# A change to a kernel

A Trainium2 kernel in Tile for eight cores. Each change is traced through the code before it is run; then its result is given, and at the end why.

## The inputs

From the reference program:

~~~python
kernel_name = 'mk_conv_preact_d2_conv_nchw256_7c378b'
~~~

The reference program's inputs, by name, type and shape, before any split over the cores:

~~~text
x: bfloat16 [2, 256, 64, 64]
L0_conv_gamma: bfloat16 [256]
L0_conv_beta: bfloat16 [256]
L0_conv_W_in: bfloat16 [1024, 256]
L0_conv_conv_w: bfloat16 [512, 1, 4]
L0_conv_conv_b: bfloat16 [512]
L0_conv_W_xp: bfloat16 [48, 512]
L0_conv_W_dt: bfloat16 [512, 16]
L0_conv_b_dt: bfloat16 [512]
L0_conv_A_log: bfloat16 [512, 16]
L0_conv_D: bfloat16 [512]
L0_conv_W_out: bfloat16 [256, 512]
L0_conv_W1: bfloat16 [1024, 256]
L0_conv_b1: bfloat16 [1024]
L0_conv_W2: bfloat16 [256, 1024]
L0_conv_b2: bfloat16 [256]
L1_conv_qkv_w: bfloat16 [768, 256]
L1_conv_qkv_b: bfloat16 [768]
~~~

## The kernel

This version passes the check below. Parts that the changes do not touch are left out, as marked.

~~~python
from concourse import mybir
import concourse.bass as bass
F32 = mybir.dt.float32
BF = mybir.dt.bfloat16
ALU = mybir.AluOpType
AF = mybir.ActivationFunctionType
AX = mybir.AxisListType
G8 = [list(range(8))]
SC = 32 ** -0.5
ENGS = (mybir.EngineType.PE, mybir.EngineType.Activation, mybir.EngineType.DVE)
ET = mybir.EngineType
THR = (50.0 * 32 ** 0.5) ** 2
LNEXP = "natural_log_exp_and_others"
def input_shard_spec():
    return {"L0_conv_A_log": (("core_a", "core_b", "hbm"), None)}
def kernel(tc, ins, outs):
# ... lines 17 to 19 left out
    W = {k[8:]: v for k, v in ins.items() if k != "x"}
    psp = nc.sync.partition_id()
    pdve = nc.vector.partition_id()
    from contextlib import ExitStack
    es = ExitStack()
    with es:
        cp = es.enter_context(tc.sbuf_pool(name="const", bufs=1))
        wk = es.enter_context(tc.sbuf_pool(name="work", bufs=1))
        dp = es.enter_context(tc.tile_pool(name="dram", bufs=2, space=bass.MemoryType.DRAM))
        misc = es.enter_context(tc.psum_pool(name="misc", bufs=2))
        yps = es.enter_context(tc.psum_pool(name="yps", bufs=1))
        sps = es.enter_context(tc.psum_pool(name="sps", bufs=2))
        pvp = es.enter_context(tc.psum_pool(name="pvp", bufs=1))
        def mp():
            return misc.tile([128, 512], F32, name="mp", tag="mp")
# ... lines 35 to 37 left out
        with nc.allow_non_contiguous_dma(reason="small"):
            def xload(b):
                xb = x[b].rearrange("(ct p) t -> p ct t", p=128)
                nc.sync.dma_start(out=xs[b][:, :, 0, 3:131], in_=xb[:, :, bass.ds(psp * 128, 128)])
                nc.sync.dma_start(out=xs[b][:, :, 0, 0:3], in_=xb[:, :, bass.ds((psp * 128 + 4093) % 4096, 3)])
                for s in range(1, 4):
                    nc.sync.dma_start(out=xs[b][:, :, s, :], in_=xb[:, :, bass.ds(psp * 128 + (1024 * s - 3), 131)])
            xload(0)
            win_n = wk.tile([128, 4, 256], BF, name="win_n", tag="dtb", bufs=5)
            nc.scalar.dma_start(out=win_n[:], in_=W["W_in"][0:512].rearrange("(p b) c -> p b c", b=4))
            cw_n = cp.tile([128, 4, 4], BF, name="cw_n")
            nc.scalar.dma_start(out=cw_n[:], in_=W["conv_w"].rearrange("(p b) o k -> p b (o k)", b=4))
            wz_n = wk.tile([128, 4, 256], BF, name="wz_n", tag="dtb", bufs=5)
            nc.scalar.dma_start(out=wz_n[:], in_=W["W_in"][512:1024].rearrange("(p b) c -> p b c", b=4))
            wxp_n = wk.tile([48, 512], BF, name="wxp_n", tag="xy")
            nc.scalar.dma_start(out=wxp_n[:], in_=W["W_xp"][:, :])
            xload(1)
            wdt_n = cp.tile([128, 4, 16], BF, name="wdt_n")
            nc.sync.dma_start(out=wdt_n[:], in_=W["W_dt"].rearrange("(p b) r -> p b r", b=4))
            al16 = cp.tile([16, 8, 8], BF, name="al16")
            nc.sync.dma_start(out=al16[:], in_=W["A_log"].rearrange("(a b) (h n) -> a (b h) n", b=4, n=8))
            vecs = cp.tile([128, 3, 4], BF, name="vecs")
            for j, nm in enumerate(("conv_b", "b_dt", "D")):
                nc.sync.dma_start(out=vecs[:, j, :], in_=W[nm].rearrange("(p b) -> p b", b=4))
# ... lines 62 to 73 stand in the diff
            nc.sync.dma_start(out=wq_n[:], in_=W["qkv_w"].rearrange("(z h) c -> z h c", z=3)[:, bass.ds(psp * 32, 32), :])
            bq_n = cp.tile([1, 3, 32], BF, name="bq_n")
            nc.sync.dma_start(out=bq_n[:], in_=W["qkv_b"].rearrange("(o z h) -> o z h", o=1, z=3)[:, :, bass.ds(psp * 32, 32)])
        ident = cp.tile([128, 128], BF, name="ident")
        nc.gpsimd.memset(ident[:], 1.0)
        nc.gpsimd.affine_select(out=ident[:], in_=ident[:], compare_op=ALU.is_equal, fill=0.0, base=0, pattern=[[-1, 128]], channel_multiplier=1)
        ones256 = cp.tile([128, 128], BF, name="ones256")
        nc.gpsimd.memset(ones256[:], 1.0 / 256.0)
# ... lines 82 to 99 left out
        nc.gpsimd.tensor_copy(rep16[:], ident[0:16, 0:16].unsqueeze(1).to_broadcast([16, 8, 16]))
        sel = cp.tile([128, 4, 64], BF, name="sel")
        nc.gpsimd.memset(sel[:], 0.0)
        i2 = wk.tile([128, 2, 256], BF, name="i2", tag="hid")
        nc.gpsimd.memset(i2[:], 0.0)
        for ct in range(2):
            nc.gpsimd.tensor_copy(i2[:, ct, 128 * ct:128 * ct + 128], ident[:])
        brow = cp.tile([1, 3, 128], BF, name="brow")
        nc.gpsimd.memset(brow[:], 0.0)
        for h in range(2):
# ... lines 110 to 116 stand in the diff
        sta = cp.tile([128, 8, 8], F32, name="sta")
        for b in range(2):
            for ct in range(2):
                b6 = wk.tile([128, 6], F32, name="b6", tag="b6", bufs=4)
                nc.vector.bn_stats(out=b6[:], in_=xs[b][:, ct, :, 3:131])
                nc.vector.bn_aggr(out=st[:, 2 * b + ct, :], in_=b6[:])
        nc.vector.tensor_copy(stf[:, :, 0], st[:, :, 0])
        nc.vector.tensor_mul(stf[:, :, 1], st[:, :, 0], st[:, :, 0])
        nc.vector.tensor_add(stf[:, :, 1], stf[:, :, 1], st[:, :, 1])
# ... lines 126 to 131 stand in the diff
        for j in range(16):
            e = nc.gpsimd if j % 3 == 2 else nc.vector
            e.tensor_scalar(diag[:, j, :], ident[:], cwf[:, j:j + 1], None, ALU.mult)
        wtap = cp.tile([128, 2, 4, 512], BF, name="wtap")
        wzT = cp.tile([128, 2, 4, 128], BF, name="wzT")
        for b4 in range(4):
            ps = sps.tile([128, 1024], F32, name="sp", tag="sp")
            for ct in range(2):
                nc.tensor.matmul(ps[:, 512 * ct:512 * ct + 512], win_n[:, b4, ct * 128:ct * 128 + 128], diag[:, 4 * b4:4 * b4 + 4, :], start=True, stop=True)
            nc.vector.tensor_copy(wtap[:, 0, b4, :], ps[:, 0:512])
            nc.scalar.copy(wtap[:, 1, b4, :], ps[:, 512:1024])
        for ct in range(2):
            ps = mp()
            for b4 in range(4):
                nc.tensor.matmul(ps[:, b4 * 128:b4 * 128 + 128], wz_n[:, b4, ct * 128:ct * 128 + 128], ident[:], start=True, stop=True)
            nc.scalar.copy(wzT[:, ct].rearrange("p b q -> p (b q)"), ps[:])
        wxT = cp.tile([128, 4, 48], BF, name="wxT")
        ps = mp()
        psv = ps[:, 0:192].rearrange("p (b o) -> p b o", b=4)
        wxv = wxp_n[:].rearrange("o (p b) -> o b p", b=4)
        for b4 in range(4):
            nc.tensor.matmul(psv[:, b4, :], wxv[:, b4, :], ident[0:48, 0:48], start=True, stop=True)
        nc.scalar.copy(wxT[:], psv)
        wBC = cp.tile([128, 4, 32, 16], BF, name="wBC")
        nc.gpsimd.tensor_copy(wBC[:], wxT[:, :, 16:48].unsqueeze(3).to_broadcast([128, 4, 32, 16]))
        wdT = cp.tile([16, 4, 128], BF, name="wdT")
        ps = mp()
# ... lines 159 to 164 stand in the diff
        nc.vector.tensor_copy(gbf[:], gb[:])
        def gn(avg, k, nm):
            v = cp.tile([128, k], F32, name=nm + "v")
            r = cp.tile([128, k], F32, name=nm + "r")
            nmr = cp.tile([128, k], F32, name=nm + "n")
            m = avg[:, :, 0]
            nc.vector.tensor_mul(v[:], m, m)
            nc.vector.tensor_sub(v[:], avg[:, :, 1], v[:])
            nc.scalar.activation(v[:], v[:], AF.Ln, bias=eps[:])
            nc.scalar.activation(r[:], v[:], AF.Exp, scale=-0.5)
            nc.vector.scalar_tensor_tensor(nmr[:], m, -1.0, r[:], ALU.mult, ALU.mult)
            return r, nmr
        sred = cp.tile([128, 8], F32, name="sred")
        nc.vector.tensor_reduce(sred[:], sta[:].rearrange("p r f -> p f r"), axis=AX.X, op=ALU.add)
        ps = mp()
        nc.tensor.matmul(ps[:, 0:8], gmat[:].rearrange("p g e -> p (g e)"), sred[:], start=True, stop=True)
        avg1 = cp.tile([128, 4, 2], F32, name="avg1")
        nc.vector.tensor_scalar(avg1[:].rearrange("p a b -> p (a b)"), ps[:, 0:8], 0.125, None, ALU.mult)
        r1, nmr1 = gn(avg1, 4, "g1")
# ... lines 184 to 189 stand in the diff
                xf = xs[b][:, ct].rearrange("p s i -> p (s i)")
                k = 2 * b + ct
                nc.vector.tensor_scalar(xg[:, ct, :], xf, r1[:, k:k + 1], nmr1[:, k:k + 1], ALU.mult, ALU.add)
                nc.scalar.activation(sq[:, ct, :], xf, AF.Square, bias=nmr1[:, k:k + 1], scale=r1[:, k:k + 1])
            yn = cp.tile([128, 2, 4, 131], BF, name=f"yn{b}", tag="yn0" if b == 0 else "vt1")
            d["yn"] = yn
            ynf = yn[:].rearrange("p c s i -> p c (s i)")
            for h in range(2):
                sl = slice(262 * h, 262 * h + 262)
                pp = sps.tile([128, 1024], F32, name="sp", tag="sp")
                pm, pe = pp[:, 0:262], pp[:, 512:774]
                for ct in range(2):
                    nc.tensor.matmul(pm, ones256[:], xg[:, ct, sl], start=ct == 0, stop=ct == 1)
                for ct in range(2):
                    nc.tensor.matmul(pe, ones256[:], sq[:, ct, sl], start=ct == 0, stop=ct == 1)
                va = wk.tile([128, 262], F32, name="va", tag="hc", bufs=2)
                rs = wk.tile([128, 262], F32, name="rs", tag="hc", bufs=2)
                xc = wk.tile([128, 2, 262], F32, name="xc", tag="h", bufs=3)
                nc.scalar.activation(va[:], pm, AF.Square)
                for ct in range(2):
                    nc.vector.tensor_sub(xc[:, ct], xg[:, ct, sl], pm)
                nc.vector.tensor_sub(va[:], pe, va[:])
                nc.scalar.activation(va[:], va[:], AF.Ln, bias=eps[:])
                nc.scalar.activation(rs[:], va[:], AF.Exp, scale=-0.5)
                nc.vector.tensor_mul(xc[:], xc[:], rs[:].unsqueeze(1).to_broadcast([128, 2, 262]))
                for ct in range(2):
                    nc.vector.tensor_scalar(ynf[:, ct, sl], xc[:, ct], gbf[:, 0, ct:ct + 1], gbf[:, 1, ct:ct + 1], ALU.mult, ALU.add)
                if h == 0:
                    nc.vector.tensor_scalar(yn[:, :, 0, 0:3], yn[:, :, 0, 0:3], mk[:, bass.ds(pdve, 1)], None, ALU.mult)
        def uz(b):
            d = st_b[b]
            if b == 0:
                d["u"] = cp.tile([128, 4, 4, 128], BF, name="u0")[:]
                d["sz"] = cp.tile([128, 4, 4, 128], BF, name="sz0")[:]
# ... lines 224 to 242 stand in the diff
            ps = sps.tile([128, 1024], F32, name="sp", tag="sp")
            for b2 in range(2):
                b4 = 2 * pr + b2
                pv = ps[:, 512 * b2:512 * b2 + 512].rearrange("p (s i) -> p s i", s=4)
# ... lines 247 to 286 stand in the diff
            dtx = dp.tile([16, 8, 8, 128], BF, name="dtx", tag="dtx", bufs=2)
            bcr = wk.tile([128, 8, 4, 128], BF, name="bcr", tag="bcr", bufs=2)
            with tc.collective(replica_groups=G8, shared_outs=[dtx[:], bcr[:]], sems=2, stream=f"b{b}") as cc:
                i1 = cc.remote_dma_broadcast_einops(dtx[:], d["dd"][:, s], remote_sem=cc.sems[0], rearrange="R (S a) j i -> S a j R i")
                cc.wait_inc(cc.sems[0], i1, acquire=[dtx[:]])
                i2_ = cc.remote_dma_broadcast_einops(bcr[:], d["bct"][:, s].rearrange("p c i -> p (c i)"), remote_sem=cc.sems[1], repeat="R p f -> S p R f", strict_dest=False)
                cc.wait_inc(cc.sems[1], i2_, acquire=[bcr[:]])
            for b4 in range(4):
                t = wk.tile([128, 2, 1024], BF, name="dtb", tag="dtb", bufs=5)
                nc.sync.dma_start(out=t[:].rearrange("p j t -> p (j t)"), in_=dtx[:, 2 * b4:2 * b4 + 2].rearrange("a j r i -> a (j r i)").unsqueeze(0).to_broadcast([8, 16, 2048]))
                d["dtb", 4 * s + b4] = t
            d["bcr", s] = bcr
        def A(b, k, nh):
            d = st_b[b]
            da = wk.tile([128, 1024], F32, name="da", tag="da", bufs=3)
            nc.scalar.activation(da[:], d["dtb", k][:, 0, :], AF.Exp, scale=aneg[:, 2 * (k % 4) + nh:2 * (k % 4) + nh + 1])
            d["da", k, nh] = da
        def Bm(b, k, pool=False):
            d = st_b[b]
            h = wk.tile([128, 2, 1024], BF, name="h", tag="h", bufs=3)
            bcr, dtb = d["bcr", k // 4], d["dtb", k]
            if pool:
                for nh in range(2):
                    e = nc.gpsimd if nh else nc.vector
                    e.tensor_mul(h[:, nh].rearrange("p (r i) -> p r i", r=8), dtb[:, 1, :].rearrange("p (r i) -> p r i", r=8), bcr[:, :, nh, :])
            else:
                nc.vector.tensor_mul(h[:].rearrange("p h (r i) -> p h r i", r=8),
                                     dtb[:, 1, :].rearrange("p (r i) -> p r i", r=8).unsqueeze(1).to_broadcast([128, 2, 8, 128]),
# ... lines 315 to 317 left out
        def Sc(b, k, nh, last=False):
            d = st_b[b]
            s, b4 = k // 4, k % 4
            h, hc = d["h", k], d["hc", k]
            init = 0.0 if s == 0 else d["carry"][:, b4, nh:nh + 1]
            nc.vector.tensor_tensor_scan(h[:, nh, :], d["da", k, nh][:], h[:, nh, :], init, ALU.mult, ALU.add)
            e = nc.vector if last else nc.gpsimd
            e.tensor_mul(hc[:, nh].rearrange("p (r i) -> p r i", r=8), h[:, nh].rearrange("p (r i) -> p r i", r=8), d["bcr", s][:, :, 2 + nh, :])
            if s < 3:
                nc.gpsimd.tensor_copy(d["carry"][:, b4, nh:nh + 1], h[:, nh, 1023:1024])
        def C(b, k):
            d = st_b[b]
# ... lines 330 to 333 left out
            for nh in range(2):
                for hf in range(2):
                    nc.tensor.matmul(yp[64 * hf:64 * hf + 64, :], sel[:, b4, :],
                                     hc[:, nh, :].rearrange("p (r i) -> p r i", r=8)[:, :, 64 * hf:64 * hf + 64],
                                     start=b4 == 0 and nh == 0, stop=b4 == 3 and nh == 1, skip_group_check=True)
        def D(b, s, eng):
            d = st_b[b]
            ys = wk.tile([128, 8, 64], BF, name="ys", tag="ys", bufs=1)
            if eng == "v":
                nc.vector.tensor_copy(ys[:].rearrange("p r i -> p (r i)"), d["yp"][:])
            else:
                nc.scalar.copy(ys[:].rearrange("p r i -> p (r i)"), d["yp"][:])
            yt = wk.tile([128, 8, 64], BF, name="yt", tag="yt", bufs=1)
            with tc.collective(replica_groups=G8, shared_outs=[yt[:]], sems=1, stream=f"b{b}") as cc:
# ... lines 348 to 401 stand in the diff
            t1 = wk.tile([128, 4, 128], BF, name="t1", tag="t1", bufs=1)
            for hf in range(2):
                nc.vector.tensor_add(t1[:, :, 64 * hf:64 * hf + 64], yt[:, 4 * hf:4 * hf + 4, :], ud[:, :, s, 64 * hf:64 * hf + 64])
            ym = wk.tile([128, 4, 128], BF, name="ym", tag="ym", bufs=1)
            nc.vector.tensor_mul(ym[:], t1[:], d["sz"][:, :, s, :])
            ps = mp()
            for ct in range(2):
                for b4 in range(4):
                    nc.tensor.matmul(ps[:, ct * 128:ct * 128 + 128], woT[:, b4, ct * 128:ct * 128 + 128], ym[:, b4, :], start=b4 == 0, stop=b4 == 3)
            d["pw"] = ps
        def P1b(b, s):
            d = st_b[b]
            ps, yn = d["pw"], d["yn"]
            y2 = wk.tile([128, 2, 128], BF, name="y2", tag="y2", bufs=2)
            xy = wk.tile([128, 2, 128], F32, name="xy", tag="xy", bufs=1)
            nc.vector.tensor_add(xy[:], ps[:, 0:256].rearrange("p (c i) -> p c i", c=2), yn[:, :, s, 3:131])
# ... lines 418 to 422 left out
        def P2a(b, g):
            d = st_b[b]
            y2, hid = d["y2"], d["hid"]
            ps = mp()
            for m in range(4):
                o = ps[:, m * 128:m * 128 + 128]
                mm = 4 * g + m
                for ct in range(2):
                    nc.tensor.matmul(o, w1T[:, ct, mm * 128:mm * 128 + 128], y2[:, ct, :], start=ct == 0, stop=False)
                nc.tensor.matmul(o, b1row[:, mm * 128:mm * 128 + 128], onerow[:], start=False, stop=True)
            nc.scalar.activation(hid[:, 4 * g:4 * g + 4, :].rearrange("p m i -> p (m i)"), ps[:], AF.Gelu)
        def P2b(b):
            d = st_b[b]
            hid = d["hid"]
            ps = mp()
            for ct in range(2):
                for m in range(8):
                    nc.tensor.matmul(ps[:, ct * 128:ct * 128 + 128], w2T[:, m, ct * 128:ct * 128 + 128], hid[:, m, :], start=m == 0, stop=m == 7)
            d["pf"] = ps
        def P3(b, s):
            d = st_b[b]
# ... lines 444 to 459 left out
        def prep(b):
            d = st_b[b]
            xa = d["xa"]
            sr = cp.tile([128, 4], F32, name="sr", tag="sr")
            x32 = xa[:].rearrange("p s r f -> p (s r) f")[:, :, 128:132]
            nc.vector.tensor_reduce(sr[:], x32.rearrange("p q f -> p f q"), axis=AX.X, op=ALU.add)
            ps = mp()
            nc.tensor.matmul(ps[:, 0:4], gmat[:].rearrange("p g e -> p (g e)"), sr[:], start=True, stop=True)
# ... lines 468 to 473 stand in the diff
            nc.vector.tensor_sub(mh[:, :, 1], m, mh[:, :, 0])
            ws = cp.tile([128, 2, 384], BF, name="ws", tag="ws")
            for ct in range(2):
                nc.vector.tensor_scalar(ws[:, ct, :], wqt[:, ct].rearrange("p z o -> p (z o)"), r[:, ct:ct + 1], None, ALU.mult)
            ps = mp()
            for z in range(3):
                for ct in range(2):
# ... lines 481 to 483 left out
            nc.vector.tensor_sub(bz[:], bqf[:], pz[:, :, 0])
# ... lines 485 to 493 left out
        def K(b, c, eng="a"):
            d = st_b[b]
            ws, xb, bz, kr = d["ws"], d["xb"], d["bz"], d["kr"]
            s, hf = c // 2, c % 2
            ps = mp()
# ... lines 499 to 501 left out
            if eng == "a":
                nc.scalar.activation(kr[:, sl], ps[:], AF.Identity, bias=bz[:, 1:2])
            else:
                nc.vector.tensor_scalar(kr[:, sl], ps[:], bz[:, 1:2], None, ALU.add)
        def Kn(b, c):
            d = st_b[b]
# ... lines 508 to 510 left out
            ps = mp()
# ... lines 512 to 514 left out
        def Q(b, s):
            d = st_b[b]
            ws, xb, bz, qr = d["ws"], d["xb"], d["bz"], d["qr"]
            ps = mp()
# ... lines 519 to 522 left out
        def Qn(b, s):
            d = st_b[b]
            for h in range(2):
# ... lines 526 to 528 left out
                ps = mp()
# ... lines 530 to 532 left out
        def X(b, s):
            d = st_b[b]
            xb, bz, xo = d["xb"], d["bz"], d["xo"]
            xp = mp()
            for h in range(2):
                for ct in range(2):
                    nc.tensor.matmul(xp[64 * h:64 * h + 32].rearrange("p (r i) -> p r i", r=4), xsel[:, ct, :], xb[s][:, 4 * h:4 * h + 4, 128 * ct:128 * ct + 128], start=ct == 0, stop=ct == 1, skip_group_check=True)
            for h in range(2):
                nc.vector.tensor_scalar(xo[64 * h:64 * h + 32, s, :], xp[64 * h:64 * h + 32, :], bz[64 * h:64 * h + 32, 2:3], None, ALU.add)
        def V(b, c):
            d = st_b[b]
            ws, xb, vt = d["ws"], d["xb"], d["vt"]
            ps = mp()
# ... lines 546 to 550 left out
        def guard(b):
            d = st_b[b]
            mx = cp.tile([128, 2], BF, name="gmx", tag="gmx")
            nc.vector.tensor_reduce(mx[:], d["ns"][:], axis=AX.X, op=ALU.max)
            ps = mp()
            for z in range(2):
                nc.tensor.matmul(ps[0:1, 128 * z:128 * z + 128], mx[:, z:z + 1], ident[:], start=True, stop=True)
            m2 = cp.tile([1, 2], F32, name="gm2", tag="gm2")
            nc.vector.tensor_reduce(m2[:], ps[0:1, 0:256].rearrange("p (z j) -> p z j", z=2), axis=AX.X, op=ALU.max)
            fl = cp.tile([1, 1], mybir.dt.int32, name="gfl", tag="gfl")
            nc.vector.tensor_scalar(fl[:], m2[:, 0:1], m2[:, 1:2], THR, ALU.mult, ALU.is_ge)
            d["fl"] = fl
        def true_max(b):
            d = st_b[b]
            qr, kr = d["qr"], d["kr"]
            for t in range(32):
                h, blk, c = t % 2, t // 8, (t // 2) % 4
                mm = wk.tile([128, 8], F32, name="mm", tag="b6", bufs=4)
                for g in range(8):
                    sp = sps.tile([128, 1024], F32, name="sp", tag="sp")
                    nc.tensor.matmul(sp[:, 0:512], qr[64 * h:64 * h + 32, blk, 128 * c:128 * c + 128], kr[64 * h:64 * h + 32, 512 * g:512 * g + 512], start=True, stop=True)
                    nc.vector.tensor_reduce(mm[:, g:g + 1], sp[:, 0:512], axis=AX.X, op=ALU.max)
                m1 = wk.tile([128, 1], F32, name="m1", tag="pst", bufs=2)
                nc.vector.tensor_reduce(m1[:], mm[:], axis=AX.X, op=ALU.max)
                hl = wk.tile([128, 34], BF, name="hl", tag="y2", bufs=2)
                nc.vector.memset(hl[:], 0.0)
                nc.vector.tensor_scalar(hl[:, 32:33], m1[:], -1.0, None, ALU.mult)
                nc.vector.scalar_tensor_tensor(hl[:, 33:34], m1[:], -1.0, hl[:, 32:33], ALU.mult, ALU.subtract)
                ps = sps.tile([128, 1024], F32, name="sp", tag="sp")
                nc.tensor.matmul(ps[64 * h:64 * h + 34, 0:128], hl[:], ident[:], start=True, stop=True)
                nc.vector.tensor_copy(qr[64 * h + 32:64 * h + 34, blk, 128 * c:128 * c + 128], ps[64 * h + 32:64 * h + 34, 0:128])
        class Att:
# ... lines 583 to 588 stand in the diff
                sp = sps.tile([128, 1024], F32, name="sp", tag="sp")
                for h in range(2):
                    nc.tensor.matmul(sp[:, 512 * h:512 * h + 512], d["kr"][64 * h:64 * h + 34, 128 * j:128 * j + 128], d["qr"][64 * h:64 * h + 34, blk, :], start=True, stop=True)
                self.sp[i] = sp
                self.ns += 1
            def E(self, sp):
                pe = wk.tile([128, 1024], BF, name="pe", tag="pe", bufs=4)
                nc.scalar.activation(pe[:], sp[:], AF.Exp, scale=SC)
                return pe
            def PV(self, j, pe, pv):
                for h in range(2):
                    nc.tensor.matmul(pv[64 * h:64 * h + 64, :], self.d["vt"][:, j, :], pe[:, 512 * h:512 * h + 512], start=j == 0, stop=j == 31, skip_group_check=True)
            def step(self):
                i = self.i
                blk, j = divmod(i, 32)
                while self.ns < min(i + 2, self.lim):
                    self.S()
                pe = self.E(self.sp.pop(i))
                if self.ns < min(i + 3, self.lim):
                    self.S()
                self.pend.append((blk, j, pe))
                hold = j < 2 and blk > 1
                if not hold:
                    for _ in range(2):
# ... lines 613 to 618 stand in the diff
                    self.pv = pvp.tile([128, 512], F32, name="pv", tag="pv")
                self.PV(j, pe, self.pv)
                if j == 31:
                    if blk == 0:
                        self.check()
                    self.norm(blk)
            def check(self):
                b, d = self.b, self.d
                flag = nc.values_load(d["fl"][0:1, 0:1], min_val=0, max_val=1, engines=ENGS)
                with tc.If(flag > 0):
                    true_max(b)
                    for j in range(32):
                        self.ns = j
                        self.S()
                        self.PV(j, self.E(self.sp.pop(j)), self.pv)
                self.ns, self.lim = 32, 128
            def norm(self, blk):
                b, d, pv = self.b, self.d, self.pv
# ... lines 637 to 639 left out
                fo = pc[0:32, :].bitcast(BF)
                nc.vector.tensor_copy(pc[:], pv[:])
                if b == 1 and blk == 3:
                    for h in range(2):
                        r = slice(64 * h + 32, 64 * h + 64)
                        nc.scalar.activation(rr[r, :], pc[r, :], AF.Ln)
                        nc.scalar.activation(rr[r, :], rr[r, :], AF.Exp, scale=-1.0)
                else:
                    nc.vector.reciprocal(rr[:], pc[:])
                for h in range(2):
# ... lines 650 to 655 stand in the diff
                    cc.wait_inc(cc.sems[0], i1, acquire=[fa[:]])
# ... lines 657 to 684 stand in the diff
            s, b4 = k // 4, k % 4
            if k < 15:
                A(0, k + 1, 0)
                A(0, k + 1, 1)
            Bm(0, k)
# ... lines 690 to 703 stand in the diff
                P2a(0, 0)
                P2a(0, 1)
            if b4 == 3 and s:
                P2b(0)
                P3(0, s - 1)
        C(0, 15)
        D(0, 3, "a")
        uz(1)
        conv(1, 0)
# ... lines 713 to 718 left out
        conv(1, 1)
        zgate(1, 0)
        zgate(1, 1)
# ... lines 722 to 726 left out
        at = Att(0)
        task = {}
        def add(i, f, *a):
            task.setdefault(i, []).append((f, a))
        def preps(b, o):
# ... lines 732 to 734 left out
                    add(o + 3 * c - 2, K, b, c + 1, "v")
            for c in range(8):
                add(o + 3 * c, Kn, b, c)
            for s in range(4):
                if s:
                    add(o + 5 * s, Q, b, s)
                add(o + 5 * s + 1, Qn, b, s)
# ... lines 742 to 750 stand in the diff
        add(9, exch, 1, 0)
        add(10, exch, 1, 1)
        o = 16
        add(o - 2, A, 1, 0, 0)
        add(o - 1, A, 1, 0, 1)
        for k in range(16):
            i = o + (11 * k) // 2
            s, b4 = k // 4, k % 4
            if k < 15:
                add(i, A, 1, k + 1, 0)
                add(i + 3, A, 1, k + 1, 1)
            add(i, Bm, 1, k, True)
            add(i, Sc, 1, k, 0)
            if b4 == 2 and s:
                add(i + 2, P1b, 1, s - 1)
            add(i + 3, Sc, 1, k, 1)
            if k:
                add(i + 3, C, 1, k - 1)
            if b4 == 0:
                if s:
                    add(i + 3, D, 1, s - 1, "v")
                if s < 2:
                    add(i + 4, exch, 1, s + 2)
            if b4 == 1 and s:
                add(i + 4, P1a, 1, s - 1)
            if b4 == 2 and s:
                add(i + 4, P2a, 1, 0)
                add(i + 4, P2a, 1, 1)
            if b4 == 3 and s:
                add(i + 1, P2b, 1)
                add(i + 4, P3, 1, s - 1)
        i = o + 88
        add(i + 3, C, 1, 15)
        add(i + 3, D, 1, 3, "v")
# ... lines 785 to 790 left out
        add(i + 22, prep, 1)
        add(i + 23, Q, 1, 0)
        add(i + 23, K, 1, 0, "v")
        add(i + 23, V, 1, 0)
        add(i + 23, K, 1, 1, "v")
        n = 0
        for i in range(128):
# ... lines 798 to 814 stand in the diff
~~~

## The check

Each version is built for the chip and then run in the instruction-level simulator with its race detector on. The run must end, and the outputs must be finite and agree with the reference within bounds. A version can fail by a data race, a semaphore race, a deadlock, NaN or inf, wrong values, a read of memory that it has not written, or a refusal by the build. The simulator fills memory that was never written with NaN and refuses most reads of bytes that still belong to an earlier tile. Tile gives a tile its slot at its first write; tiles of one tag take their slots in the order in which the code first writes them, while other ready work may be reordered; a deadlock over slots is found when the kernel is built.

## Change 1, to the kernel above

~~~diff
--- before.py
+++ after.py
@@ -62,12 +62,13 @@
             gb = cp.tile([128, 3, 2], BF, name="gb")
             for j, nm in enumerate(("gamma", "beta", "b2")):
                 nc.sync.dma_start(out=gb[:, j, :], in_=W[nm].rearrange("(ct p) -> p ct", p=128))
-            wo_n = wk.tile([128, 2, 512], BF, name="wo_n", tag="dtb", bufs=5)
+            wo_n = cp.tile([128, 2, 512], BF, name="wo_n", tag="qr0")
             nc.sync.dma_start(out=wo_n[:], in_=W["W_out"].rearrange("(ct p) d -> p ct d", p=128))
-            w1_n = wk.tile([128, 8, 256], BF, name="w1_n", tag="dtb", bufs=5)
-            nc.sync.dma_start(out=w1_n[:], in_=W["W1"].rearrange("(m p) c -> p m c", p=128))
-            w2_n = wk.tile([128, 2, 1024], BF, name="w2_n", tag="dtb", bufs=5)
-            nc.sync.dma_start(out=w2_n[:], in_=W["W2"].rearrange("(ct p) h -> p ct h", p=128))
+            w12_n = cp.tile([128, 2, 2048], BF, name="w12_n", tag="kr0")
+            w1_n = w12_n[:, 0].rearrange("p (m c) -> p m c", c=256)
+            w2_n = w12_n[:, 1].rearrange("p (k h) -> p k h", k=2)
+            nc.sync.dma_start(out=w1_n, in_=W["W1"].rearrange("(m p) c -> p m c", p=128))
+            nc.sync.dma_start(out=w2_n, in_=W["W2"].rearrange("(ct p) h -> p ct h", p=128))
             b1row = cp.tile([1, 1024], BF, name="b1row")
             nc.sync.dma_start(out=b1row[:], in_=W["b1"].rearrange("(o h) -> o h", o=1))
             wq_n = cp.tile([96, 256], BF, name="wq_n")
@@ -110,7 +111,7 @@
             nc.gpsimd.memset(brow[:, 1, 64 * h + 32:64 * h + 34], 1.0)
         wqt = cp.tile([128, 2, 3, 128], BF, name="wqt")
         nc.gpsimd.memset(wqt[:], 0.0)
-        order = es.enter_context(tc.manual_schedule(engines={ET.PE, ET.Activation, ET.DVE}))
+        order = es.enter_context(tc.manual_schedule(engines={ET.PE, ET.Activation, ET.DVE, ET.Pool}))
         nc.scalar.preload_act_table_set(LNEXP)
         st = cp.tile([128, 4, 2], F32, name="st")
         stf = cp.tile([128, 4, 2], F32, name="stf")
@@ -126,6 +127,8 @@
         with tc.collective(replica_groups=G8, shared_outs=[sta[:]], sems=1) as cc:
             inc = cc.remote_dma_broadcast_einops(sta[:], stf[:].rearrange("p a b -> p (a b)"), remote_sem=cc.sems[0], repeat="R p f -> S p R f")
             cc.wait_inc(cc.sems[0], inc, acquire=[sta[:]])
+        seln = cp.tile([128, 16], F32, name="seln")
+        nc.vector.tensor_reduce(seln[:], ident[:].rearrange("p (n a) -> p a n", a=16), axis=AX.X, op=ALU.add)
         cwf = cp.tile([128, 16], F32, name="cwf")
         nc.vector.tensor_copy(cwf[:], cw_n[:].rearrange("p b k -> p (b k)"))
         diag = wk.tile([128, 16, 128], BF, name="diag", tag="h", bufs=3)
@@ -159,6 +162,8 @@
         for b4 in range(4):
             nc.tensor.matmul(ps[0:16, b4 * 128:b4 * 128 + 128], wdt_n[:, b4, :], ident[:], start=True, stop=True)
         nc.scalar.copy(wdT[:].rearrange("r b p -> r (b p)"), ps[0:16, :])
+        for b4 in range(4):
+            nc.gpsimd.tensor_copy(sel[:, b4, 16 * b4:16 * b4 + 16], seln[:])
         vf = cp.tile([128, 3, 4], F32, name="vf")
         nc.vector.tensor_copy(vf[:], vecs[:])
         gbf = cp.tile([128, 3, 2], F32, name="gbf")
@@ -184,6 +189,8 @@
         st_b = [dict() for _ in range(2)]
         def norm_ln(b):
             d = st_b[b]
+            if b:
+                nc.scalar.preload_act_table_set(LNEXP)
             xg = wk.tile([128, 2, 524], BF, name="xg", tag="da", bufs=3)
             sq = wk.tile([128, 2, 524], BF, name="sq", tag="da", bufs=3)
             for ct in range(2):
@@ -224,19 +231,20 @@
             else:
                 t = cp.tile([128, 2, 4, 4, 128], BF, name="uz1", tag="kr1")
                 d["u"], d["sz"] = t[:, 0], t[:, 1]
-        def conv(b, pr):
+        def conv(b, pr, s0=0, n_s=4):
             d = st_b[b]
             yn, u = d["yn"], d["u"]
+            w = 128 * n_s
             ps = sps.tile([128, 1024], F32, name="sp", tag="sp")
             for b2 in range(2):
                 b4 = 2 * pr + b2
-                pv = ps[:, 512 * b2:512 * b2 + 512].rearrange("p (s i) -> p s i", s=4)
+                pv = ps[:, 512 * b2:512 * b2 + w].rearrange("p (s i) -> p s i", s=n_s)
                 n = 0
                 for ct in range(2):
                     for k in range(4):
-                        nc.tensor.matmul(pv, wtap[:, ct, b4, k * 128:k * 128 + 128], yn[:, ct, :, k:k + 128], start=n == 0, stop=n == 7)
+                        nc.tensor.matmul(pv, wtap[:, ct, b4, k * 128:k * 128 + 128], yn[:, ct, s0:s0 + n_s, k:k + 128], start=n == 0, stop=n == 7)
                         n += 1
-                nc.scalar.activation(u[:, b4], pv, AF.Silu, bias=vf[:, 0, b4:b4 + 1])
+                nc.scalar.activation(u[:, b4, s0:s0 + n_s], pv, AF.Silu, bias=vf[:, 0, b4:b4 + 1])
         def zgate(b, pr):
             d = st_b[b]
             yn, sz = d["yn"], d["sz"]
@@ -247,40 +255,45 @@
                 for ct in range(2):
                     nc.tensor.matmul(pv, wzT[:, ct, b4, :], yn[:, ct, :, 3:131], start=ct == 0, stop=ct == 1)
             nc.scalar.activation(sz[:, 2 * pr:2 * pr + 2].rearrange("p b s i -> p (b s i)"), ps[:], AF.Silu)
-        def xproj(b):
-            d = st_b[b]
-            u = d["u"]
-            ps = mp()
-            for b4 in range(4):
-                nc.tensor.matmul(ps[0:16, :], wxT[:, b4, 0:16], u[:, b4].rearrange("p s i -> p (s i)"), start=b4 == 0, stop=b4 == 3)
-            pdt = wk.tile([16, 512], BF, name="pdt", tag="t1")
-            nc.vector.tensor_copy(pdt[:], ps[0:16, :])
-            d["pdt"] = pdt
+        def pre_alloc(b):
+            d = st_b[b]
             d["dd"] = wk.tile([128, 4, 8, 128], BF, name="dd", tag="dd")
             d["bct"] = wk.tile([128, 4, 4, 128], BF, name="bct", tag="bct")
-        def dtg(b, b4):
-            d = st_b[b]
-            dd, pdt, u = d["dd"], d["pdt"], d["u"]
-            ps = mp()
-            nc.tensor.matmul(ps[:], wdT[:, b4, :], pdt[:], start=True, stop=True)
-            nc.scalar.activation(dd[:, :, 2 * b4, :], ps[:].rearrange("p (s i) -> p s i", s=4), AF.Softplus, bias=vf[:, 1, b4:b4 + 1])
-            nc.vector.tensor_mul(dd[:, :, 2 * b4 + 1, :], dd[:, :, 2 * b4, :], u[:, b4])
-        def bcg(b, j, eng):
-            d = st_b[b]
-            u, bct = d["u"], d["bct"]
+            d["carry"] = cp.tile([128, 4, 2], BF, name=f"carry{b}")
+        def xproj(b, s0=0, n_s=4):
+            d = st_b[b]
+            u, w = d["u"], 128 * n_s
             ps = mp()
             for b4 in range(4):
-                nc.tensor.matmul(ps[:], wBC[:, b4, 8 * j:8 * j + 8, :].rearrange("p n a -> p (n a)"), u[:, b4].rearrange("p s i -> p (s i)"), start=b4 == 0, stop=b4 == 3)
-            pv = ps[:].rearrange("p (s i) -> p s i", s=4)
+                nc.tensor.matmul(ps[0:16, 0:w], wxT[:, b4, 0:16], u[:, b4, s0:s0 + n_s].rearrange("p s i -> p (s i)"), start=b4 == 0, stop=b4 == 3)
+            pdt = wk.tile([16, 512], BF, name="pdt", tag="t1")
+            nc.vector.tensor_copy(pdt[:, 0:w], ps[0:16, 0:w])
+            d["pdt"] = pdt
+        def dtg(b, pr, s0=0, n_s=4):
+            d = st_b[b]
+            dd, pdt, u, w = d["dd"], d["pdt"], d["u"], 128 * n_s
+            ps = sps.tile([128, 1024], F32, name="sp", tag="sp")
+            for b2 in range(2):
+                b4 = 2 * pr + b2
+                pv = ps[:, 512 * b2:512 * b2 + w]
+                nc.tensor.matmul(pv, wdT[:, b4, :], pdt[:, 0:w], start=True, stop=True)
+                nc.scalar.activation(dd[:, s0:s0 + n_s, 2 * b4, :], pv.rearrange("p (s i) -> p s i", s=n_s), AF.Softplus, bias=vf[:, 1, b4:b4 + 1])
+                nc.vector.tensor_mul(dd[:, s0:s0 + n_s, 2 * b4 + 1, :], dd[:, s0:s0 + n_s, 2 * b4, :], u[:, b4, s0:s0 + n_s])
+        def bcg(b, j, eng, s0=0, n_s=4):
+            d = st_b[b]
+            u, bct, w = d["u"], d["bct"], 128 * n_s
+            ps = mp()
+            for b4 in range(4):
+                nc.tensor.matmul(ps[:, 0:w], wBC[:, b4, 8 * j:8 * j + 8, :].rearrange("p n a -> p (n a)"), u[:, b4, s0:s0 + n_s].rearrange("p s i -> p (s i)"), start=b4 == 0, stop=b4 == 3)
+            pv = ps[:, 0:w].rearrange("p (s i) -> p s i", s=n_s)
             if eng == "v":
-                nc.vector.tensor_copy(bct[:, :, j, :], pv)
+                nc.vector.tensor_copy(bct[:, s0:s0 + n_s, j, :], pv)
             else:
-                nc.scalar.copy(bct[:, :, j, :], pv)
+                nc.scalar.copy(bct[:, s0:s0 + n_s, j, :], pv)
         def finish_pre(b):
             d = st_b[b]
             for b4 in range(4):
-                nc.gpsimd.tensor_scalar(d["u"][:, b4], d["u"][:, b4], vf[:, 2, b4:b4 + 1], None, ALU.mult)
-            d["carry"] = cp.tile([128, 4, 2], BF, name=f"carry{b}")
+                nc.vector.tensor_scalar(d["u"][:, b4], d["u"][:, b4], vf[:, 2, b4:b4 + 1], None, ALU.mult)
             d["xa"] = cp.tile([128, 4, 8, 132], F32, name=f"xa{b}", tag="xa")
         def exch(b, s):
             d = st_b[b]
@@ -348,54 +361,45 @@
                 i1 = cc.remote_dma_broadcast_einops(yt[:], ys[:], remote_sem=cc.sems[0], rearrange="R (j a) S i -> S (R a) j i", sizes={"a": 16})
                 cc.wait_inc(cc.sems[0], i1, acquire=[yt[:]])
             d["yt", s] = yt
-        def weights2(eng):
-            def ev(n, o, i_):
-                if n % 2:
-                    nc.scalar.copy(o, i_)
-                else:
-                    nc.vector.tensor_copy(o, i_)
-            woT = cp.tile([128, 4, 256], BF, name="woT")
+        woT = cp.tile([128, 4, 256], BF, name="woT")
+        w1T = cp.tile([128, 2, 1024], BF, name="w1T")
+        w2T = cp.tile([128, 8, 256], BF, name="w2T")
+        bqf = cp.tile([128, 3], F32, name="bqf")
+        xsel = cp.tile([128, 2, 32], BF, name="xsel")
+        def w_out():
             wov = wo_n[:].rearrange("c ct (p b) -> c ct b p", b=4)
             for ct in range(2):
                 ps = mp()
                 for b4 in range(4):
                     nc.tensor.matmul(ps[:, b4 * 128:b4 * 128 + 128], wov[:, ct, b4, :], ident[:], start=True, stop=True)
-                ev(ct, woT[:, :, ct * 128:ct * 128 + 128], ps[:].rearrange("p (b c) -> p b c", b=4))
-            w1T = cp.tile([128, 2, 1024], BF, name="w1T")
-            for ct in range(2):
-                for g in range(2):
-                    ps = mp()
-                    for m in range(4):
-                        nc.tensor.matmul(ps[:, m * 128:m * 128 + 128], w1_n[:, 4 * g + m, ct * 128:ct * 128 + 128], ident[:], start=True, stop=True)
-                    ev(g, w1T[:, ct, 512 * g:512 * g + 512], ps[:])
-            w2T = cp.tile([128, 8, 256], BF, name="w2T")
-            for ct in range(2):
-                for g in range(2):
-                    ps = mp()
-                    for m in range(4):
-                        nc.tensor.matmul(ps[:, m * 128:m * 128 + 128], w2_n[:, ct, (4 * g + m) * 128:(4 * g + m) * 128 + 128], ident[:], start=True, stop=True)
-                    ev(g, w2T[:, 4 * g:4 * g + 4, ct * 128:ct * 128 + 128], ps[:].rearrange("p (m c) -> p m c", m=4))
+                nc.scalar.copy(woT[:, :, ct * 128:ct * 128 + 128], ps[:].rearrange("p (b c) -> p b c", b=4))
+            nc.vector.tensor_copy(xsel[:], i2[:, :, bass.ds(pdve * 32, 32)])
+        def w_1(ct):
+            for g in range(2):
+                ps = mp()
+                for m in range(4):
+                    nc.tensor.matmul(ps[:, m * 128:m * 128 + 128], w1_n[:, 4 * g + m, ct * 128:ct * 128 + 128], ident[:], start=True, stop=True)
+                nc.scalar.copy(w1T[:, ct, 512 * g:512 * g + 512], ps[:])
+        def w_2(ct):
+            for g in range(2):
+                ps = mp()
+                for m in range(4):
+                    nc.tensor.matmul(ps[:, m * 128:m * 128 + 128], w2_n[:, ct, (4 * g + m) * 128:(4 * g + m) * 128 + 128], ident[:], start=True, stop=True)
+                nc.scalar.copy(w2T[:, 4 * g:4 * g + 4, ct * 128:ct * 128 + 128], ps[:].rearrange("p (m c) -> p m c", m=4))
+        def w_q():
             ps = mp()
             psv = ps[:, 0:192].rearrange("p (c o) -> p c o", c=2)
             for ct in range(2):
                 nc.tensor.matmul(psv[:, ct, :], wq_n[:, ct * 128:ct * 128 + 128], ident[0:96, 0:96], start=True, stop=True)
             for ct in range(2):
                 for h in range(2):
-                    ev(h, wqt[:, ct, :, 64 * h:64 * h + 32], psv[:, ct, :].rearrange("p (z o) -> p z o", z=3))
+                    nc.scalar.copy(wqt[:, ct, :, 64 * h:64 * h + 32], psv[:, ct, :].rearrange("p (z o) -> p z o", z=3))
             for h in range(2):
                 nc.gpsimd.tensor_copy(brow[:, :, 64 * h:64 * h + 32], bq_n[:])
             ps = mp()
             for z in range(3):
                 nc.tensor.matmul(ps[:, z:z + 1], brow[:, z, :], onerow[:, 0:1], start=True, stop=True)
-            bqf = cp.tile([128, 3], F32, name="bqf")
-            nc.vector.tensor_copy(bqf[:], ps[:, 0:3])
-            xsel = cp.tile([128, 2, 32], BF, name="xsel")
-            nc.vector.tensor_copy(xsel[:], i2[:, :, bass.ds(pdve * 32, 32)])
-            seln = cp.tile([128, 16], F32, name="seln")
-            nc.vector.tensor_reduce(seln[:], ident[:].rearrange("p (n a) -> p a n", a=16), axis=AX.X, op=ALU.add)
-            for b4 in range(4):
-                nc.vector.tensor_copy(sel[:, b4, 16 * b4:16 * b4 + 16], seln[:])
-            return woT, w1T, w2T, bqf, xsel
+            nc.scalar.copy(bqf[:], ps[:, 0:3])
         def P1a(b, s):
             d = st_b[b]
             yt, ud = d["yt", s], d["u"]
@@ -468,6 +472,7 @@
             avg = cp.tile([128, 2, 2], F32, name="avg", tag="avg")
             nc.vector.tensor_scalar(avg[:].rearrange("p a b -> p (a b)"), ps[:, 0:4], 1.0 / 32.0, None, ALU.mult)
             m = avg[:, :, 0]
+            nc.scalar.preload_act_table_set(LNEXP)
             r, _ = gn(avg, 2, f"g2{b}")
             mh = cp.tile([128, 2, 2], BF, name="mh", tag="mh")
             nc.vector.tensor_copy(mh[:, :, 0], m)
@@ -583,6 +588,7 @@
             def __init__(self, b):
                 self.b, self.d, self.i, self.sp, self.pend, self.ns = b, st_b[b], 0, {}, [], 0
                 self.lim = 32
+                self.later = []
             def S(self):
                 d, i = self.d, self.ns
                 blk, j = divmod(i, 32)
@@ -613,6 +619,13 @@
                         if self.pend:
                             self.pop()
                 self.i += 1
+                if self.later and self.later[0][0] < self.i:
+                    self.send()
+            def end(self):
+                while self.pend:
+                    self.pop()
+                while self.later and self.b == 1:
+                    self.send()
             def pop(self):
                 blk, j, pe = self.pend.pop(0)
                 if j == 0:
@@ -650,6 +663,10 @@
                     nc.vector.tensor_mul(rr[64 * h:64 * h + 32, :], pc[64 * h:64 * h + 32, :], rr[64 * h + 32:64 * h + 64, :])
                 for h in range(2):
                     nc.vector.tensor_add(fo[:, 512 * h:512 * h + 512], rr[64 * h:64 * h + 32, :], xo[64 * h:64 * h + 32, blk, :])
+                self.later.append((self.i + 7, blk, fo))
+            def send(self):
+                _, blk, fo = self.later.pop(0)
+                b = self.b
                 fa = dp.tile([32, 8, 1024], BF, name="fa", tag="fa", bufs=2)
                 with tc.collective(replica_groups=G8, shared_outs=[fa[:]], sems=1, stream="out") as cc:
                     i1 = cc.remote_dma_broadcast_einops(fa[:], fo, remote_sem=cc.sems[0], repeat="R p f -> S p R f")
@@ -657,28 +674,25 @@
                 nc.sync.dma_start(out=out[b].rearrange("(r c) h w -> c r (h w)", c=32)[:, :, 1024 * blk:1024 * blk + 1024], in_=fa[:])
         norm_ln(0)
         uz(0)
-        conv(0, 0)
-        conv(0, 1)
-        zgate(0, 0)
-        xproj(0)
-        zgate(0, 1)
-        for b4 in range(4):
-            dtg(0, b4)
+        pre_alloc(0)
+        conv(0, 0, 0, 2)
+        conv(0, 1, 0, 2)
+        xproj(0, 0, 2)
+        dtg(0, 0, 0, 2)
+        dtg(0, 1, 0, 2)
         for j in range(4):
-            bcg(0, j, "va"[j % 2])
-        finish_pre(0)
+            bcg(0, j, "va"[j % 2], 0, 2)
         exch(0, 0)
+        exch(0, 1)
         ps = mp()
         nc.tensor.matmul(ps[:, 0:64], rep16[:].rearrange("a n c -> a (n c)"), al16[:].rearrange("a q n -> a (q n)"), start=True, stop=True)
         am = wk.tile([128, 8, 8], F32, name="am", tag="ys")
         nc.vector.tensor_mul(am[:], ps[:, 0:64].rearrange("p (q n) -> p q n", n=8), m16[:].unsqueeze(1).to_broadcast([128, 8, 8]))
         aneg = cp.tile([128, 8], F32, name="aneg")
         nc.vector.tensor_reduce(aneg[:], am[:], axis=AX.X, op=ALU.add)
+        norm_ln(1)
         nc.scalar.activation(aneg[:], aneg[:], AF.Exp)
         nc.vector.tensor_scalar(aneg[:], aneg[:], -1.0, None, ALU.mult)
-        norm_ln(1)
-        woT, w1T, w2T, bqf, xsel = weights2(None)
-        exch(0, 1)
         A(0, 0, 0)
         A(0, 0, 1)
         for k in range(16):
@@ -690,14 +704,34 @@
             Sc(0, k, 0, last=k == 15)
             if b4 == 2 and s:
                 P1b(0, s - 1)
-            Sc(0, k, 1, last=k == 15)
             if k:
                 C(0, k - 1)
-            if b4 == 0:
-                if s:
-                    D(0, s - 1, "a")
-                if s < 2:
-                    exch(0, s + 2)
+            if b4 == 0 and s:
+                D(0, s - 1, "a")
+                if s < 3:
+                    exch(0, s + 1)
+            Sc(0, k, 1, last=k == 15)
+            if k == 0:
+                conv(0, 0, 2, 2)
+                conv(0, 1, 2, 2)
+                zgate(0, 0)
+                zgate(0, 1)
+                xproj(0, 2, 2)
+            if k == 1:
+                dtg(0, 0, 2, 2)
+                dtg(0, 1, 2, 2)
+                for j in range(4):
+                    bcg(0, j, "va"[j % 2], 2, 2)
+            if k == 2:
+                finish_pre(0)
+                w_out()
+                w_1(0)
+            if k == 3:
+                w_1(1)
+                w_2(0)
+            if k == 4:
+                w_2(1)
+                w_q()
             if b4 == 1 and s:
                 P1a(0, s - 1)
             if b4 == 2 and s:
@@ -742,9 +776,10 @@
                 add(o + 5 * s + 3, X, b, s)
             add(o + 23, guard, b)
         preps(0, 0)
+        add(0, pre_alloc, 1)
         add(1, xproj, 1)
-        for b4 in range(4):
-            add(4, dtg, 1, b4)
+        add(4, dtg, 1, 0)
+        add(4, dtg, 1, 1)
         for j in range(4):
             add(5 + j, bcg, 1, j, "v")
         add(9, finish_pre, 1)
@@ -798,17 +833,18 @@
             at.step()
             for f, a in task.pop(i, []):
                 f(*a)
-        while at.pend:
-            at.pop()
+        at.end()
         for i in sorted(task):
             for f, a in task[i]:
                 f(*a)
+        old = at
         task = {}
         preps(1, 0)
         at = Att(1)
         for i in range(128):
             at.step()
+            if i == 7:
+                old.send()
             for f, a in task.pop(i, []):
                 f(*a)
-        while at.pend:
-            at.pop()
+        at.end()
~~~

### Trace

1. The hunks in diff order:
   - `wo_n` leaves tag "dtb" for `cp` tag "qr0". `w1_n` and `w2_n` become halves of `w12_n`, tag "kr0".
   - Pool joins `manual_schedule`.
   - `seln` is built early on DVE, and `sel` is filled on Pool.
   - `norm_ln(1)` and `prep` preload LNEXP.
   - `conv`, `xproj`, `dtg` and `bcg` take a slot range (`s0`, `n_s`). `dtg` covers two `b4` per call and moves from `mp()` to a tile of tag "sp".
   - `pre_alloc` makes `dd`, `bct` and `carry`. `finish_pre` moves to DVE.
   - `weights2` splits into `w_out`, `w_1`, `w_2` and `w_q`.
   - `Att` gains `later`, `send` and `end`, so the output collective is delayed.
   - The batch 0 scan loop takes the second half of the pre-work, and `exch` moves there.
   - Batch 1 tasks now have two `dtg` calls at step 4, and `old.send()` runs at i == 7.

2. Weight tiles. `w12_n` is 2 × 2048 × 2 = 8192 bytes per partition. Its half 0 viewed with c=256 gives 8 × 256, and half 1 gives 2 × 1024; both match the DMA sources. `wo_n` takes 2048 bytes. Readers are `w_out` at k=2, `w_1` at k=2 and 3, and `w_2` at k=3 and 4. The lines that create the later "qr0" and "kr0" tiles are left out, so nothing is concluded about them.

3. Does `sel` have a value before its first reader? Pool memsets it, and `nc.gpsimd.tensor_copy(sel[:, b4, 16 * b4:16 * b4 + 16], seln[:])` runs in the prologue. The first reader is `C(0, 0)` at k=1. Pool touches SBUF only here, so the operands are legal.

4. Halved pre-work for batch 0. First pass: s0=0, n_s=2, w=256. `pv` is 256 columns of a 512-column bank, viewed [128, 2, 128], and the moving operand `yn[:, ct, 0:2, k:k + 128]` has the same 256 elements. `dd[:, 0:2]` and `bct[:, 0:2]` feed `exch(0, 0)` and `exch(0, 1)`. Second pass: `conv` with s0=2 at k=0, `dtg` and `bcg` at k=1, and `exch(0, 2)` at k=4. Can the in-place scaling of `u` by D come too early? `finish_pre(0)` stands at k == 2, after every `xproj`, `dtg` and `bcg` of batch 0, and before `P1a(0, 0)` at k=5. Every slice is written before it is read.

5. "sp" slots in the prologue and scan. `sps` is opened with `bufs=2`, and no `sps.tile` call overrides it. In the batch 0 phase each user (`conv`, `zgate`, `dtg`) writes its tile by matmul and drains it in the same call. Each third tile therefore waits on readers that stand earlier in program order on ACT, so that phase is free of a cycle.

6. `dtg` also runs for batch 1, inside the attention loop: `add(4, dtg, 1, 0)` and `add(4, dtg, 1, 1)`. The question is what holds the two "sp" slots when those tasks run. The loop is `at.step()` followed by `for f, a in task.pop(i, [])`. In `step`, S is called `while self.ns < min(i + 2, self.lim)`; then E pops tile i; then S is called once more if `self.ns < min(i + 3, self.lim)`. `lim` is 32.
   - i=0: S(0) and S(1) take slots 0 and 1. E(0) reads slot 0. S(2) takes slot 0, and ns=3. Tiles 1 and 2 are unread at step end.
   - i=1: ns=3 is not below 3. E(1) reads slot 1. S(3) takes slot 1, and ns=4. Tiles 2 and 3 are unread.
   - i=4: ns=6 is not below 6. E(4) reads slot 0. S(6) takes slot 0, and ns=7. Tiles 5 (slot 1) and 6 (slot 0) are unread.

   Both slots are thus occupied when the tasks of step 4 begin.

7. `dtg(1, 0)` then asks for `ps = sps.tile([128, 1024], F32, name="sp", tag="sp")`. Its first write is `nc.tensor.matmul(pv, wdT[:, b4, :], ...)` on PE. Both slots are held by tiles 5 and 6, so this one needs one of them to come free; in ACT's program order the first to be freed is the slot of tile 5, whose only reader is E(5): `nc.scalar.activation(pe[:], sp[:], AF.Exp, scale=SC)`. E(5) is issued at step 5, after the tasks of step 4.

8. Could ACT run E(5) earlier and free the slot? `manual_schedule` names `ET.PE`, `ET.Activation` and `ET.DVE`, before the change as after, so ACT keeps program order. `dtg` itself places `AF.Softplus` on ACT ahead of E(5), and that Softplus reads `pv`, the matmul's result. The Trainium skill's PSUM page states that the ScalarE queue is strict FIFO, so nothing on the chip lets E(5) pass either. The ring is: matmul waits for E(5)'s release, E(5) stands behind Softplus, and Softplus waits for the matmul. No semaphore or other engine breaks it.

9. Did the earlier text contain the same ring? It had `ps = mp()` in `dtg`, tag "mp" from `misc`, which attention's S never takes. Of the other printed tasks in the loop, `xproj`, `bcg`, `prep`, `K`, `Kn`, `Q`, `Qn`, `X`, `V`, `guard`, `P1a`, `P2a` and `P2b` use `mp()`, and the rest draw no "sp" tile. `conv(1, ...)` and `zgate(1, ...)` use "sp" but are issued before `at = Att(0)`. `true_max` uses "sp" only inside `check`, reached when `lim` = 32 has stopped S and every E of block 0 has been issued. So the moved line is the first to draw from "sp" with two score tiles outstanding.

10. Delayed sends. `norm` appends `(self.i + 7, blk, fo)`, and `step` sends once that number is below `self.i`. Block 3 of batch 0 is normalised in `end()`, stays queued because `self.b == 1` is false, and is sent by `old.send()` at i == 7, long before batch 1's first `norm`. Batch 1 drains in its own `end()`. The order on stream "out" stays 0 to 3 per batch.

11. Pool order and `exch(1, 2)`. It is queued at step 20, while its `bcr` (bufs=2) needs the slot of `exch(1, 0)`, which Pool still reads in `Bm` and `Sc` up to step 35. Whether this is a second ring depends on the engine that carries the collective's instructions, which no printed line shows. It is left open and not needed.

12. Weighing. The "sp" ring of steps 6 to 8 is fixed by program order on PE and ACT, holds on every schedule and uses only printed lines. A deadlock over slots is found when the kernel is built, ahead of any race or value check. The forecast is a deadlock at `dtg(1, 0)` in step 4 of `Att(0)`.

Verdict before the run: it deadlocks (chance of passing: 4 in 100).

### Result

The version deadlocked.

~~~text
concourse.bass_interp.DeadlockException: Deadlock detected!
Tile sp_1597 (needed by I-1598, InstMatmult from kernel.py::279) is waiting for a slot of tag 'sp' (without tag= or offset=, a tile's tag is its name) of pool 'sps' (bufs=2); all of that tag's slots are held by sp_1556, sp_1588.
If the tiles on a line above must be live at the same time, raise bufs= for their tag or give some of them another tag.
Core 0, ins I-1599, InstActivation from kernel.py::280 deadlocked waiting for instruction I-1598, InstMatmult from kernel.py::279 to complete in instruction I-1599
Core 0, ins I-1600, InstTensorTensor from kernel.py::281 deadlocked waiting for instruction I-1599, InstActivation from kernel.py::280 to complete in instruction I-1600
Core 0, ins I-1601, InstMatmult from kernel.py::279 deadlocked waiting for instruction I-1599, InstActivation from kernel.py::280 to complete in instruction I-1601
Core 0, ins I-1601, InstMatmult from kernel.py::279 deadlocked waiting for instruction I-1598, InstMatmult from kernel.py::279 to start in instruction I-1601
Core 0, ins I-1602, InstActivation from kernel.py::280 deadlocked waiting for instruction I-1601, InstMatmult from kernel.py::279 to complete in instruction I-1602
Core 0, ins I-1602, InstActivation from kernel.py::280 deadlocked waiting for instruction I-1599, InstActivation from kernel.py::280 to start in instruction I-1602
Core 0, ins I-1603, InstTensorTensor from kernel.py::281 deadlocked waiting for instruction I-1602, InstActivation from kernel.py::280 to complete in instruction I-1603
Core 0, ins I-1603, InstTensorTensor from kernel.py::281 deadlocked waiting for instruction I-1600, InstTensorTensor from kernel.py::281 to start in instruction I-1603
Core 0, ins I-1605, InstMatmult from kernel.py::279 deadlocked wai
~~~

## Trying a fix

Steps 6 to 8 found it: sp_1597 is dtg's tile, I-1598 its matmul, I-1599 its Softplus; sp_1556 and sp_1588 are score tiles. Batch 1 needs "mp". Step 11's exch(1, 2) likely repeats the slip on Pool, so it moves behind Sc(1, 3, 1).

~~~diff
--- before.py
+++ after.py
@@ -273,8 +273,11 @@
             d = st_b[b]
             dd, pdt, u, w = d["dd"], d["pdt"], d["u"], 128 * n_s
-            ps = sps.tile([128, 1024], F32, name="sp", tag="sp")
+            ps = None if b else sps.tile([128, 1024], F32, name="sp", tag="sp")
             for b2 in range(2):
                 b4 = 2 * pr + b2
-                pv = ps[:, 512 * b2:512 * b2 + w]
+                c0 = 0 if b else 512 * b2
+                if b:
+                    ps = mp()
+                pv = ps[:, c0:c0 + w]
                 nc.tensor.matmul(pv, wdT[:, b4, :], pdt[:, 0:w], start=True, stop=True)
                 nc.scalar.activation(dd[:, s0:s0 + n_s, 2 * b4, :], pv.rearrange("p (s i) -> p s i", s=n_s), AF.Softplus, bias=vf[:, 1, b4:b4 + 1])
@@ -805,6 +808,6 @@
                 if s:
                     add(i + 3, D, 1, s - 1, "v")
-                if s < 2:
-                    add(i + 4, exch, 1, s + 2)
+                if 0 < s < 3:
+                    add(i + 4, exch, 1, s + 1)
             if b4 == 1 and s:
                 add(i + 4, P1a, 1, s - 1)
~~~

Batch 1's dtg no longer draws from "sp", and each of its "mp" tiles is drained in the same call, as before the change; batch 0 keeps "sp". PSUM space is unchanged. exch(1, 2) and exch(1, 3) move to steps 42 and 64, behind the last readers of the old bcr tiles and ahead of A(1, 8, 0) at 54 and A(1, 12, 0) at 76. What remains is Pool's fixed order and the life of fo in left-out lines. Chance of passing: 73 in 100.

The patched version passed the check.

The pass confirms that taking batch 1's `dtg` off "sp" cures the ring for the check; the patched version was not run on a chip. It gives up the paired "sp" tile in batch 1 and keeps it in batch 0. The other hunk guesses at left-out lines about Pool, no run tested it alone, and it may add more order than needed. No other printed task draws from "sp" beside two unread score tiles.

## Why change 1 failed

The deciding rule comes from the code and the message: a tile never gets its slot if the slot can be freed only by an instruction of a fixed-order engine that stands behind another instruction waiting for that tile. The earlier passing kernel had the same two outstanding score tiles, protected by `ps = mp()` in `dtg`, since attention's `S` does not use `misc`.

On a chip. The build stops while the instructions are being ordered, so no program exists and nothing reaches a chip.

The trace in hindsight. The forecast of a deadlock at `dtg(1, 0)` was right, and steps 6 to 8 decided it.

Step 10 is false in "Block 3 of batch 0 is normalised in `end()`". At i=127, j is 31, so `hold` is false, and the printed `for _ in range(2):` with `self.pop()` empties `pend`; `norm(3)` runs inside that step. It queues 134, which is not below 128, so the send still falls to `old.send()`.

Step 5 is also inexact in "each user (`conv`, `zgate`, `dtg`)" and in "on ACT". `norm_ln` draws "sp" tiles too, and they are read on DVE as well, by `tensor_sub`. Those tiles are drained within the call, so the step's conclusion stands.

Step 1 is false in "`exch` moves there". The scan loop already held `exch(0, s + 2)`; the change only moves `exch(0, 2)` from k=0 to k=4 and `exch(0, 3)` from k=4 to k=8, while `exch(0, 1)` stays ahead of the loop. The forecast does not rest on this.

The failing run does not settle step 11, which rested on unseen lines. Neither does the patched version, which issues `exch(1, 2)` at step 42, after the last reads at step 35. The later "qr0" and "kr0" tiles of step 2 are not settled by the failing run, but the patched version keeps step 2's lines and passed.

To carry over. When a helper's tile moves to another tag, list every place that calls the helper and count how many tiles of that tag are still unread there. If all slots are held and the reader that would free the needed slot stands, on an engine of fixed order, behind an instruction that waits directly or indirectly for the helper's tile, the build deadlocks.
